# Causal masking of the shifted attention scores moved from a TensorE mask product to a GpSimd select on the exponentiated tile

A Trainium2 kernel in raw Bass, reviewed for correctness before it was run.

## The reference

~~~python
import numpy as np
import jax
import jax.numpy as jnp
def _softmax(x, axis=-1):
    return jax.nn.softmax(x, axis=axis)
def _gelu(x):
    return jax.nn.gelu(x, approximate=True)
def _silu(x):
    return jax.nn.silu(x)
def _sigmoid(x):
    return jax.nn.sigmoid(x)
def _layernorm(x, axis=-1, eps=1e-05):
    m = jnp.mean(x, axis=axis, keepdims=True)
    v = jnp.var(x, axis=axis, keepdims=True)
    return (x - m) / jnp.sqrt(v + eps)
def _scatter_add(tgt, idx, src, axis=0):
    return tgt.at[idx].add(src)
def _segment_sum(src, seg, n):
    return jax.ops.segment_sum(src, seg, n)
kernel_name = 'mk_seq_postln_d1_jaxref_r8_e421c1'
def setup_inputs(seed: int=0):
    np.random.seed(seed)
    _w = jnp.asarray
    def _L0_attn_setup():
        import jax, jax.numpy as jnp
        import numpy as np
        NEG_INF = -1e+30
        def rotary_pos_emb(x):
            B, T, H, D = x.shape
            exponents = (jnp.arange(0, D, 2)[:D // 2] // D).astype(jnp.float32)
            freqs = 1.0 / jnp.power(jnp.float32(1000.0), exponents)
            theta = jnp.arange(T, dtype=jnp.float32)[:, None] * freqs[None, :]
            cos = jnp.cos(theta)[None, :, None, :]
            sin = jnp.sin(theta)[None, :, None, :]
            xr = x.astype(jnp.float32).reshape(B, T, H, D // 2, 2)
            x0, x1 = (xr[..., 0], xr[..., 1])
            out = jnp.stack([x0 * cos - x1 * sin, x0 * sin + x1 * cos], axis=-1)
            return out.reshape(B, T, H, D).astype(x.dtype)
        def attention_fwd(x, wq, wk, wv, wo, n_heads=32):
            B, T, C = x.shape
            hd = C // n_heads
            xq = (x @ wq.T).reshape(B, T, n_heads, hd)
            xk = (x @ wk.T).reshape(B, T, n_heads, hd)
            xv = (x @ wv.T).reshape(B, T, n_heads, hd)
            xq = rotary_pos_emb(xq)
            xk = rotary_pos_emb(xk)
            scale = hd ** (-0.5)
            scores = jnp.einsum('bqhd,bkhd->bhqk', xq, xk) * scale
            causal = jnp.tril(jnp.ones((T, T), dtype=bool))
            scores = jnp.where(causal[None, None], scores, NEG_INF)
            probs = jax.nn.softmax(scores.astype(jnp.float32), axis=-1).astype(xq.dtype)
            out = jnp.einsum('bhqk,bkhd->bqhd', probs, xv).reshape(B, T, C)
            return out @ wo.T
        key = jax.random.key(seed)
        ks = jax.random.split(key, 5)
        B, T, C = (2, 256, 512)
        s = 0.02
        return {'x': jax.random.normal(ks[0], (B, T, C), jnp.float32), 'wq': jax.random.normal(ks[1], (C, C), jnp.float32) * s, 'wk': jax.random.normal(ks[2], (C, C), jnp.float32) * s, 'wv': jax.random.normal(ks[3], (C, C), jnp.float32) * s, 'wo': jax.random.normal(ks[4], (C, C), jnp.float32) * s}
    _L0_attn_in = _L0_attn_setup()
    def _L0_ffn_setup():
        import jax, jax.numpy as jnp
        import numpy as np
        HIDDEN = 512
        INTER = 1376
        def _ternary_quantize(w):
            scale = jnp.mean(jnp.abs(w))
            return jnp.clip(jnp.round(w / scale), -1.0, 1.0) * scale
        key = jax.random.key(seed)
        kx, kg, ku, kd = jax.random.split(key, 4)
        x = jax.random.normal(kx, (2, 256, HIDDEN), dtype=jnp.float32)
        w_gate = _ternary_quantize(jax.random.normal(kg, (INTER, HIDDEN), dtype=jnp.float32) * 0.02)
        w_up = _ternary_quantize(jax.random.normal(ku, (INTER, HIDDEN), dtype=jnp.float32) * 0.02)
        w_down = _ternary_quantize(jax.random.normal(kd, (HIDDEN, INTER), dtype=jnp.float32) * 0.02)
        return {'x': x, 'w_gate': w_gate, 'w_up': w_up, 'w_down': w_down}
    _L0_ffn_in = _L0_ffn_setup()
    _d = {'L0_attn_x': _L0_attn_in['x'], 'L0_attn_wq': _L0_attn_in['wq'], 'L0_attn_wk': _L0_attn_in['wk'], 'L0_attn_wv': _L0_attn_in['wv'], 'L0_attn_wo': _L0_attn_in['wo'], 'L0_ffn_w_gate': _L0_ffn_in['w_gate'], 'L0_ffn_w_up': _L0_ffn_in['w_up'], 'L0_ffn_w_down': _L0_ffn_in['w_down']}
    _x0 = _d['L0_attn_x']
    _d['L0_attn_x'] = jax.random.normal(jax.random.fold_in(jax.random.key(seed), 1), (4, 256, 512), dtype=_x0.dtype)
    del _x0
    return _d
def reference(L0_attn_x, L0_attn_wq, L0_attn_wk, L0_attn_wv, L0_attn_wo, L0_ffn_w_gate, L0_ffn_w_up, L0_ffn_w_down):
    def _L0_attn_ref(x, wq, wk, wv, wo):
        import jax, jax.numpy as jnp
        import numpy as np
        NEG_INF = -1e+30
        def rotary_pos_emb(x):
            B, T, H, D = x.shape
            exponents = (jnp.arange(0, D, 2)[:D // 2] // D).astype(jnp.float32)
            freqs = 1.0 / jnp.power(jnp.float32(1000.0), exponents)
            theta = jnp.arange(T, dtype=jnp.float32)[:, None] * freqs[None, :]
            cos = jnp.cos(theta)[None, :, None, :]
            sin = jnp.sin(theta)[None, :, None, :]
            xr = x.astype(jnp.float32).reshape(B, T, H, D // 2, 2)
            x0, x1 = (xr[..., 0], xr[..., 1])
            out = jnp.stack([x0 * cos - x1 * sin, x0 * sin + x1 * cos], axis=-1)
            return out.reshape(B, T, H, D).astype(x.dtype)
        def attention_fwd(x, wq, wk, wv, wo, n_heads=32):
            B, T, C = x.shape
            hd = C // n_heads
            xq = (x @ wq.T).reshape(B, T, n_heads, hd)
            xk = (x @ wk.T).reshape(B, T, n_heads, hd)
            xv = (x @ wv.T).reshape(B, T, n_heads, hd)
            xq = rotary_pos_emb(xq)
            xk = rotary_pos_emb(xk)
            scale = hd ** (-0.5)
            scores = jnp.einsum('bqhd,bkhd->bhqk', xq, xk) * scale
            causal = jnp.tril(jnp.ones((T, T), dtype=bool))
            scores = jnp.where(causal[None, None], scores, NEG_INF)
            probs = jax.nn.softmax(scores.astype(jnp.float32), axis=-1).astype(xq.dtype)
            out = jnp.einsum('bhqk,bkhd->bqhd', probs, xv).reshape(B, T, C)
            return out @ wo.T
        return attention_fwd(x, wq, wk, wv, wo)
    def _L0_ffn_ref(x, w_gate, w_up, w_down):
        import jax, jax.numpy as jnp
        import numpy as np
        HIDDEN = 512
        INTER = 1376
        def _ternary_quantize(w):
            scale = jnp.mean(jnp.abs(w))
            return jnp.clip(jnp.round(w / scale), -1.0, 1.0) * scale
        xf = x.astype(jnp.float32) / 128.0
        gate = jnp.einsum('bsh,ih->bsi', xf, w_gate)
        up = jnp.einsum('bsh,ih->bsi', xf, w_up)
        inter = jax.nn.silu(gate) * up
        inter_q = jnp.trunc(jnp.clip(inter * 128.0, -128.0, 127.0)).astype(jnp.int8)
        down = jnp.einsum('bsi,hi->bsh', inter_q.astype(jnp.float32), w_down)
        out = jnp.trunc(jnp.clip(down * 128.0, -128.0, 127.0)).astype(jnp.int8)
        return out
    x = L0_attn_x
    x = _layernorm(x + _L0_attn_ref(x, L0_attn_wq, L0_attn_wk, L0_attn_wv, L0_attn_wo), axis=-1)
    x = _layernorm(x + _L0_ffn_ref(x, L0_ffn_w_gate, L0_ffn_w_up, L0_ffn_w_down), axis=-1)
    return x
_drawn_inputs = setup_inputs
def setup_inputs(seed=0):
    import zlib
    import numpy as np
    out = dict(_drawn_inputs(seed))
    spreads = {}
    factors = {'L0_attn_wq': 8.0, 'L0_attn_wk': 7.902}
    for name, (base, spread) in spreads.items():
        noise = np.random.default_rng([zlib.crc32(name.encode()), seed]).standard_normal(out[name].shape)
        drawn = base * np.exp(spread * noise) if base else spread * noise
        out[name] = jnp.asarray(drawn.astype(out[name].dtype))
    for name, factor in factors.items():
        out[name] = (out[name] * factor).astype(out[name].dtype)
    return out
~~~

## The kernel before

This version passed the check below.

Parts that the change does not touch are left out, as marked.

~~~python
import concourse.bass as bass
from concourse import mybir
from contextlib import ExitStack
F32 = mybir.dt.float32
F32R = mybir.dt.float32r
BF16 = mybir.dt.bfloat16
ALU = mybir.AluOpType
ACT = mybir.ActivationFunctionType
P = 128
B, T, C, H, D = 4, 256, 512, 32, 16
INTER = 1376
NI = -(-INTER // P)
NT = T // P
NTT = B * NT
NC = C // P
SW = 3 * P
BIG = 1.0e30
HUGE = 3.0e38
SLOT = 8 * D
SROWS = 6 * D
QPAIR = 2
OCT = 8
PAIRS = H // QPAIR
OCTS = H // OCT
NP = B * PAIRS
NO = B * OCTS
NQ = NP // 2
MROWS = SROWS + 2 * OCT
Q_AT = (slice(0, 3), slice(3, 6, 2), slice(4, 5))
K_AT = (slice(2, 5), slice(1, 6, 4), slice(0, 1))
PIECE1, PIECE2 = 2, 5
QUARTER = 0.25
TO_HALVES = 2.0 ** 23 - 512
TO_WHOLES = 1024 - QUARTER
FROM_WHOLES = -(2.0 ** 23 + 512)
EPS = 1e-5
HALF = 512
NHALF = B * T // HALF
K_ID = 0
K_MASK = K_ID + P
K_ROT = K_MASK + 2 * P
K_HALF = K_ROT + 4 * NT
NK = K_HALF + 1
LAG_ST, LAG_PV, LAG_M = 7, 10, 5
STEPS = NP + LAG_PV - 1
R_PTS = 8
DENSE = [("proj", m, 0, (0, 1, 4, 5, 0, 1)[m], -1, 0) for m in range(6)] + [("proj", 4 + t, 1, 2 + t, -1, 0) for t in range(NT)]
TURN = []
# ... lines 49 to 64 left out
GU_STEPS = (3 * PAIRS - 1, 3 * PAIRS + 1, 3 * PAIRS + 8, 3 * PAIRS + 12)
EARLY = 2
# ... lines 67 to 72 left out
UNITS = [(0, c, 1) for c in range(NC)] + [(w, c, 2) for w in (1, 2, 3) for c in range(0, NC, 2)]
def layer(nc, xT, x, wqkvo, wgu, wd, consts, out):
    ctx = ExitStack()
    with ctx:
        def sb(name, shape, dt, where=ctx):
            return where.enter_context(nc.sbuf_tensor(name, shape, dt))
        K = sb("K", [P, NK], F32)
        ident = K[:, K_ID:K_ID + P]
        Y03 = sb("Y03", [P, 4 * C], F32)
        XH, XR, XL = [None] * 2, [None] * 2, [None] * 2
# ... lines 83 to 93 left out
        WQH = sb("WQH", [P, 3, NC, C], F32R, ph1)
        WQL = sb("WQL", [P, 3, NC, C], F32R, ph1)
        XH[0] = sb("XH0", [P, NC, T], F32R, ph1)
        with ExitStack() as phx:
            XR[0] = sb("XR0", [P, NC, T], F32, phx)
        XL[0] = sb("XL0", [P, NC, T], F32R, ph1)
        T1 = sb("T1", [P, 2, C], F32, ph1)
        RQ = sb("RQ", [P, 4, C], F32, ph1)
        QS = sb("QS", [P, 2, NT, H // 2 * P], BF16, ph1)
        QT = [sb(f"QT{o}", [P, 2, OCT, T], BF16, ph1) for o in range(OCTS)]
        with ExitStack() as ph0:
            w_raw = sb("w_raw", [P, 4, NC, C], F32, ph0)
        PTS = sb("PTS", [P, R_PTS, SW], F32, ph1)
        OT = sb("OT", [P, H // 4, T], F32, ph1)
        ON = sb("ON", [P, NT, C], F32, ph1)
        OH = sb("OH", [P, NC, T], F32R, ph1)
        OL = sb("OL", [P, NC, T], F32R, ph1)
        V = sb("V", [P, 2, NT, H, 32], F32, ph1)
        WOH = sb("WOH", [P, NC, C], F32R, ph1)
        WOL = sb("WOL", [P, NC, C], F32R, ph1)
        RES = sb("RES", [P, NT, C], F32, ph1)
        MT = sb("MT", [P, 2, T], BF16, ph1)
        MP = sb("MP", [P, 2, NT, 2, OCT], BF16, ph1)
        nb = sb("nb", [P, 2, NT, OCT], F32, ph1)
        identb = sb("identb", [P, NT, P], BF16, ph1)
        maskb = sb("maskb", [P, NT, P], BF16, ph1)
        SM = sb("SM", [P, 2, SW], BF16, ph1)
        rden = sb("rden", [P, 4, H // 2], F32, ph1)
        mv = sb("mv", [P, NT, 8], F32, ph1)
        st = sb("st", [P, NT, 6], F32, ph1)
        ph1.close()
        with ExitStack() as ph3:
            d_sb = sb("d_sb", [P, 2, C], F32, ph3)
            d_c = sb("d_c", [P, 2, C], F32, ph3)
            d_a = sb("d_a", [P, 2, C], F32, ph3)
            d_s = sb("d_s", [P, 2, C], F32, ph3)
            d_n = sb("d_n", [P, 2, 2, C], F32, ph3)
            z = sb("z", [P, 2, C], F32, ph3)
            o = sb("o", [P, 2, C], F32, ph3)
        NS = 4
        GH = sb("GH", [P, NS, 2 * NC * P], F32R)
        GL = sb("GL", [P, NS, 2 * NC * P], F32R)
        gu_raw = sb("gu_raw", [P, 2, 2 * NC * P], F32)
        YH = [sb("YH0", [P, NC, HALF], F32R)]
        YL = [sb("YL0", [P, NC, HALF], F32R)]
        f_sil = sb("f_sil", [P, EARLY, HALF], F32)
        f_v = sb("f_v", [P, 4, HALF], F32)
        wd_raw = sb("wd_raw", [P, 2, C], F32)
        f_c = sb("f_c", [P, HALF], F32)
        f_a = sb("f_a", [P, HALF], F32)
        f_s = sb("f_s", [P, HALF], F32)
        f_n = sb("f_n", [P, 2, HALF], F32)
        YH.append(sb("YH1", [P, NC, HALF], F32R))
        YL.append(sb("YL1", [P, NC, HALF], F32R))
        IQ = sb("IQ", [P, NI * B * T], F32R)
        DH = sb("DH", [P, NI, C], F32R)
        DL = sb("DL", [P, NI, C], F32R)
        bank = [ctx.enter_context(nc.psum_tensor(f"bank{i}", [P, 512], F32)) for i in range(4)]
        s_pair = ctx.enter_context(nc.psum_tensor("s_pair", [P, 2, 512], F32))
        st_pair = ctx.enter_context(nc.psum_tensor("st_pair", [P, 2, 512], F32))
        bank += [s_pair[:, 0, :], s_pair[:, 1, :], st_pair[:, 0, :], st_pair[:, 1, :]]
        bAV, bTR = bank[2], bank[3]
        bD, bG, bU = bank[2:4], bank[4:6], bank[6:8]
        names = """w_in0 w_in1 w_in2 w_in3 w_in4 w_in5 w_in6 w_in7 w_in8 w_in9 k_in x_in0 x_in1 x_in2 x_in3 xh0 xl0 xl1 xt_in0 xt_in1 xn_in gu_in0 gu_in1 wd_in0 wd_in1
                   ident mask pads v_init w_hi w_lo xh xl
                   proj vals t1 rope hi rest mid lo v_sb stk0 stk1 stk2 stk3 sc mx mp0 mp mt_t mt_c mq0 mq1 stt pr pv ot ob rd on oT oh ol yp
                   res ln_dve ln_var ln_rstd y_out yt yh yl
                   gu_hi gu_lo wd_hi wd_lo g_mm u_mm gu_out sil uv f_clip f_abs f_sgn f_whole iq
                   dn d_out o_clip o_abs o_sgn o_whole o_dve z_var z_rstd z_out stored0 stored1""".split()
        S = {n: ctx.enter_context(nc.semaphore("s_" + n)) for n in names}
        block = ctx.enter_context(nc.Block())
        def wait(eng, name, value):
            if not (isinstance(value, int) and value <= 0):
                eng.wait_ge(S[name], value)
        def slots(n, m, half, at):
            a, t = divmod(m, NT)
            return QS[:, a, t, :].rearrange("p (h k d) -> p h k d", k=8, d=D)[:, :, at, :]
        def rotated(m, half):
            heads = slice(half * (H // 2), (half + 1) * (H // 2))
            return RQ[:, m, :].rearrange("p (h o d) -> p h o d", o=1, d=D)[:, heads, :, :]
        @block.sync
        def _(sp):
            def load_xt(b):
                wait(sp, "proj", (b - 1) * 4)
                wait(sp, "vals", (b - 1) * NT)
                sp.dma_start(XR[b % 2][:, :, :], xT[b].rearrange("(c p) t -> p c t", p=P)).then_inc(S[f"xt_in{b % 2}"], 16)
            def load_xn(b):
                wait(sp, "y_out", b * NT)
                sp.dma_start(RES[:, :, :], x[b].rearrange("(t p) c -> p t c", p=P)).then_inc(S["xn_in"], 16)
            def stacks(k):
                b, o = divmod(k, OCTS)
                wait(sp, "stt", 4 * (k - OCTS) + 4)
                for a in range(2):
                    for t in range(NT):
                        sp.wait_ge(S["lo"], b * 8 + (o // 2) * 4 + a * NT + t + 1)
                        sp.dma_start_transpose(QT[o][:, a, :, t * P:(t + 1) * P],
                                               QS[:, a, t, (o % 2) * OCT * P:(o % 2 + 1) * OCT * P]).then_inc(S[f"stk{o}"], 16)
            def load_gu(i, slot):
                sp.wait_ge(S["vals"], NT * B)
                wait(sp, "gu_lo", i - 1)
                sp.dma_start(gu_raw[:, slot, :], wgu[bass.ds(i, 1)].rearrange("o p n -> p (o n)")).then_inc(S[f"gu_in{slot}"], 16)
# ... lines 195 to 240 left out
            for r in range(2):
                sp.wait_ge(S[f"stored{r}"], 16 * NTT // 2)
        @block.gpsimd
        def _(pool):
            for i in range(2):
                nc.gpsimd.memset(V[:, i, :, :, :], 0.0).then_inc(S["v_init"], 1)
                pool.wait_ge(S["v_init"], 2 * i + 1)
                nc.gpsimd.memset(V[:, i, :, :, D:D + 1], 1.0).then_inc(S["v_init"], 1)
            def split_gu(i, raw, slot):
                pool.wait_ge(S["gu_hi"], i + 1)
                nc.gpsimd.tensor_tensor(GL[:, slot, :], gu_raw[:, raw, :], GH[:, slot, :].bitcast(F32), ALU.subtract).then_inc(S["gu_lo"], 1)
            def split_wd(i, slot):
                pool.wait_ge(S["wd_hi"], i + 1)
                at = bass.ds(i, 1)
                nc.gpsimd.tensor_tensor(DL[:, at, :].rearrange("p o n -> p (o n)"), wd_raw[:, slot, :],
                                        DH[:, at, :].rearrange("p o n -> p (o n)").bitcast(F32), ALU.subtract).then_inc(S["wd_lo"], 1)
            def x_lo(n):
                pool.wait_ge(S["xh"], n)
                nc.gpsimd.tensor_tensor(XL[n % 2][:, :, :], XR[n % 2][:, :, :], XH[n % 2][:, :, :].bitcast(F32), ALU.subtract).then_inc(S["xl"], 1)
            def rest(n, half, m):
                pool.wait_ge(S["hi"], n * 8 + half * 4 + m + 1)
                nc.gpsimd.tensor_tensor(rotated(m, half), rotated(m, half), slots(n, m, half, slice(PIECE1, PIECE1 + 1)), ALU.subtract).then_inc(S["rest"], 1)
            def rstd(n, t):
                pool.wait_ge(S["ln_var"], n * NT + t + 1)
                nc.gpsimd.tensor_tensor(mv[:, t, 3:4], mv[:, t, 2:3], K[:, K_HALF:K_HALF + 1], ALU.pow).then_inc(S["ln_rstd"], 1)
            for m in range(4):
                rest(0, 0, m)
            for g in range(STEPS):
                b, s = divmod(g, PAIRS)
                if b < B:
                    for m in {1: [0], 2: [1], 3: [2], 4: [3]}.get(s, []):
                        rest(b, 1, m)
                if b + 1 < B:
                    for m in {9: [0], 10: [1], 11: [2], 12: [3]}.get(s, []):
                        rest(b + 1, 0, m)
                if b + 2 < B and s == 14:
                    x_lo(b + 2)
                if b > 1 and s in (0, 2):
                    rstd(b - 2, s // 2)
                if g in GU_STEPS:
                    i = GU_STEPS.index(g)
                    split_gu(i, i % 2, i)
            rstd(B - 1, 0)
            rstd(B - 1, 1)
            split_wd(0, 0)
            split_wd(1, 1)
            split_gu(4, 0, 0)
            split_wd(2, 0)
            split_gu(5, 1, 1)
            split_wd(3, 1)
            with pool.Fori(NS, NI - 3, 2) as i:
                for u in range(2):
                    split_gu(i + u + 2, u, u)
# ... lines 294 to 297 left out
            for t in range(NTT):
                pool.wait_ge(S["z_var"], t + 1)
                nc.gpsimd.tensor_tensor(mz[:, t % 2, 3:4], mz[:, t % 2, 2:3], K[:, K_HALF:K_HALF + 1], ALU.pow).then_inc(S["z_rstd"], 1)
        @block.scalar
        def _(act):
            def w_hi(u):
                w, c, n = UNITS[u]
                act.wait_ge(S[f"w_in{u}"], 16)
                nc.scalar.activation(WQH[:, w, c:c + n, :] if w < 3 else WOH[:, c:c + n, :], w_raw[:, w, c:c + n, :], ACT.Copy).then_inc(S["w_hi"], 1)
            def x_hi_first(c):
                act.wait_ge(S[f"x_in{c}"], 16)
                nc.scalar.activation(XH[0][:, c, :], XR[0][:, c, :], ACT.Copy).then_inc(S["xh0"], 1)
            def x_hi(n):
                act.wait_ge(S[f"xt_in{n % 2}"], (n + 1) // 2 * 16)
                wait(act, "proj", (n - 1) * 4)
                wait(act, "vals", (n - 1) * NT)
                nc.scalar.activation(XH[n % 2][:, :, :], XR[n % 2][:, :, :], ACT.Copy).then_inc(S["xh"], 1)
            def sine(n, m, at):
                a, t = divmod(m, NT)
                act.wait_ge(S["proj"], n * 4 + m + 1)
                wait(act, "rope", n * 4 + m - 1)
                sin = K[:, K_ROT + 4 * t + 2 * a + 1:K_ROT + 4 * t + 2 * a + 2]
                nc.scalar.activation(T1[:, m % 2, :], bank[at][:, :], ACT.Copy, scale=sin).then_inc(S["t1"], 1)
            def values(n, t, at):
                act.wait_ge(S["vals"], n * NT + t + 1)
                wait(act, "pv", (n - 1) * (H // 4))
                act.wait_ge(S["v_init"], 4)
                nc.scalar.activation(V[:, n % 2, t, :, 0:D], bank[at][:, :].rearrange("p (h d) -> p h d", d=D), ACT.Copy).then_inc(S["v_sb"], 1)
            def first_piece(n, half, m):
                act.wait_ge(S["rope"], n * 4 + m + 1)
                for i in range(2):
                    wait(act, f"stk{i}" if half else f"stk{2 + i}", 64 * (n + half))
                at = (Q_AT, K_AT)[m // NT][0]
                nc.scalar.activation(slots(n, m, half, at), rotated(m, half).broadcast_to((P, H // 2, 3, D)), ACT.Copy).then_inc(S["hi"], 1)
            def second_piece(n, half, m):
                act.wait_ge(S["rest"], n * 8 + half * 4 + m + 1)
                at = (Q_AT, K_AT)[m // NT][1]
                nc.scalar.activation(slots(n, m, half, at), rotated(m, half).broadcast_to((P, H // 2, 2, D)), ACT.Copy).then_inc(S["mid"], 1)
            def max_out(g):
                act.wait_ge(S["mt_t"], g + 1)
                wait(act, f"mq{g % 2}", 16 * (g // 2))
                nc.scalar.activation(MT[0:2 * OCT, g % 2, :], bAV[0:2 * OCT, T:T + P].bitcast(BF16), ACT.Copy).then_inc(S["mt_c"], 1)
                act.wait_ge(S["mt_c"], g + 1)
                act.dma_start(QT[g % OCTS][SROWS:MROWS, 0, :, :],
                              MT[0:2 * OCT, g % 2, :].rearrange("p (o t) -> p o t", o=1).broadcast_to((2 * OCT, OCT, T))).then_inc(S[f"mq{g % 2}"], 16)
            def exps(p):
                act.wait_ge(S["stt"], p + 1)
                wait(act, "pv", (2 * p - R_PTS) // 4 + 1)
                u = 2 * p % R_PTS
                nc.scalar.activation(PTS[:, u:u + 2, :], st_pair[:, :, 0:SW], ACT.Exp, scale=-1.0).then_inc(S["pr"], 1)
            def pv_out(q):
                act.wait_ge(S["pv"], q + 1)
                n, g = divmod(q, H // 4)
                wait(act, "ob", n * 4 - (NT if g < H // 8 else 0))
                nc.scalar.activation(OT[:, g, :], bAV[:, 0:T], ACT.Copy).then_inc(S["ot"], 1)
            def chan_hi(n, k):
                act.wait_ge(S["oT"], n * 2 + k + 1)
                wait(act, "yp", n * NT)
                nc.scalar.activation(OH[:, 2 * k:2 * k + 2, :], bTR[:, :].rearrange("p (c t) -> p c t", c=2), ACT.Copy).then_inc(S["oh"], 1)
            def y_hi(t, at):
                half, r = divmod(t, NTT // NHALF)
                act.wait_ge(S["yt"], t + 1)
                nc.scalar.activation(YH[half][:, :, r * P:(r + 1) * P], bank[at][:, :].rearrange("p (c t) -> p c t", c=NC), ACT.Copy).then_inc(S["yh"], 1)
            def evacuate(item):
                kind, n, b, at = item[:4]
# ... lines 363 to 368 left out
                elif kind == "gate":
                    act.wait_ge(S["g_mm"], n + 1)
                    act.wait_ge(S["lo"], 8 * B)
                    nc.scalar.activation(f_sil[:, n, :], bank[at][:, :], ACT.Copy).then_inc(S["gu_out"], 1)
                elif kind == "up":
                    act.wait_ge(S["u_mm"], n + 1)
                    for i in range(OCTS):
                        act.wait_ge(S[f"stk{i}"], 64 * B)
                    nc.scalar.activation(f_v[:, n, :], bank[at][:, :], ACT.Copy).then_inc(S["gu_out"], 1)
            def split_gu(i, raw, slot, used):
                act.wait_ge(S[f"gu_in{raw}"], (i - raw) * 8 + 16)
                wait(act, "u_mm", used)
                nc.scalar.activation(GH[:, slot, :], gu_raw[:, raw, :], ACT.Copy).then_inc(S["gu_hi"], 1)
            def split_wd(i, slot):
                act.wait_ge(S[f"wd_in{slot}"], (i - slot) * 8 + 16)
                nc.scalar.activation(DH[:, bass.ds(i, 1), :].rearrange("p o n -> p (o n)"), wd_raw[:, slot, :], ACT.Copy).then_inc(S["wd_hi"], 1)
            for c in range(NC):
                act.dma_start(w_raw[:, 0, c, :], wqkvo[0, c * P:(c + 1) * P]).then_inc(S[f"w_in{c}"], 16)
            for c in range(NC):
                x_hi_first(c)
                w_hi(c)
            w_hi(4)
            w_hi(5)
            act.wait_ge(S["k_in"], 16)
            for name, dst, at in (("ident", identb, K_ID), ("mask", maskb, K_MASK + P)):
                twice = K[:, at:at + P].rearrange("p (o k) -> p o k", o=1).broadcast_to((P, NT, P))
                nc.scalar.activation(dst[:, :, :], twice, ACT.Copy).then_inc(S[name], 1)
            sine(0, 0, DENSE[0][3])
            w_hi(6)
            first_piece(0, 0, 0)
            sine(0, 1, DENSE[1][3])
            w_hi(7)
            x_hi(1)
            first_piece(0, 0, 1)
            second_piece(0, 0, 0)
            sine(0, 2, DENSE[2][3])
            sine(0, 3, DENSE[3][3])
            second_piece(0, 0, 1)
            first_piece(0, 0, 2)
            first_piece(0, 0, 3)
            second_piece(0, 0, 2)
            second_piece(0, 0, 3)
            for t in range(NT):
                values(0, t, t)
            w_hi(8)
            w_hi(9)
            for t in range(NT):
                values(1, t, 2 + t)
# ... lines 417 to 494 left out
            for t in range(NTT):
                r = t % 2
                act.wait_ge(S["dn"], t + 1)
                if t >= 2:
                    act.wait_ge(S["o_clip"], t - 1)
                nc.scalar.activation(d_sb[:, r, :], bD[r][:, :], ACT.Copy, scale=128.0).then_inc(S["d_out"], 1)
                act.wait_ge(S["o_clip"], t + 1)
                nc.scalar.activation(d_a[:, r, :], d_c[:, r, :], ACT.Abs).then_inc(S["o_abs"], 1)
                nc.scalar.activation(d_s[:, r, :], d_c[:, r, :], ACT.Sign).then_inc(S["o_sgn"], 1)
        @block.vector
        def _(dve):
            def w_lo(u):
                w, c, n = UNITS[u]
                dve.wait_ge(S["w_hi"], u + 1)
                c = slice(c, c + n)
                hi, lo = (WQH[:, w, c, :], WQL[:, w, c, :]) if w < 3 else (WOH[:, c, :], WOL[:, c, :])
                nc.vector.tensor_tensor(lo, w_raw[:, w, c, :], hi.bitcast(F32), ALU.subtract).then_inc(S["w_lo"], 1)
            def rotate(n, m, at):
                a, t = divmod(m, NT)
                dve.wait_ge(S["t1"], n * 4 + m + 1)
                wait(dve, "lo", (n - 1) * 8 + 4 + m + 1)
                cos = K[:, K_ROT + 4 * t + 2 * a:K_ROT + 4 * t + 2 * a + 1]
                src = bank[at][:, :].rearrange("p (h e d) -> p h e d", e=2, d=D // 2)
# ... lines 518 to 521 left out
                nc.vector.scalar_tensor_tensor(out=dst[:, :, 1, :], in0=src[:, :, 1, :], scalar=cos, in1=sn[:, :, 0, :],
                                               op0=ALU.mult, op1=ALU.add).then_inc(S["rope"], 1)
            def third_piece(n, half, m):
                dve.wait_ge(S["mid"], n * 8 + half * 4 + m + 1)
                at = (Q_AT, K_AT)[m // NT][2]
                nc.vector.tensor_tensor(slots(n, m, half, at), rotated(m, half), slots(n, m, half, slice(PIECE2, PIECE2 + 1)), ALU.subtract).then_inc(S["lo"], 1)
            def maximum(p):
                dve.wait_ge(S["sc"], p + 1)
                g, u = divmod(2 * p, OCT)
                if u == 0:
                    wait(dve, "mp", g - 1)
                for half in range(2):
                    for t, cols in ((0, slice(0, P)), (1, slice(P, SW))):
                        above = K[:, K_MASK + P:K_MASK + 2 * P] if t == 0 else K[:, K_MASK:K_MASK + 2 * P]
                        last = nc.vector.tensor_tensor_reduce(out=SM[:, half, cols], in0=s_pair[:, half, cols], in1=above, scale=1.0, scalar=HUGE,
                                                              op0=ALU.add, op1=ALU.min, accum_out=nb[:, g % 2, t, u + half:u + half + 1])
                last.then_inc(S["mx"], 1)
            def max_pieces(g):
                dve.wait_ge(S["mx"], 4 * g + 4)
                wait(dve, "mt_t", g - 1)
                r = g % 2
                nc.vector.tensor_scalar(MP[:, r, :, 0, :], nb[:, r, :, :], -1.0, None, ALU.mult).then_inc(S["mp0"], 1)
                dve.wait_ge(S["mp0"], g + 1)
                nc.vector.scalar_tensor_tensor(out=MP[:, r, :, 1, :], in0=nb[:, r, :, :], scalar=-1.0, in1=MP[:, r, :, 0, :],
                                               op0=ALU.mult, op1=ALU.subtract).then_inc(S["mp"], 1)
            def normalise(n, u):
                half, t = divmod(u, NT)
                dve.wait_ge(S["ob"], n * 4 + u + 1)
                src = bTR[:, :].rearrange("p (h d) -> p h d", d=32)
                r = rden[:, u, :].rearrange("p (h o) -> p h o", o=1)
                nc.vector.reciprocal(r, src[:, :, D:D + 1]).then_inc(S["rd"], 1)
                wait(dve, "oT", n * 2)
                dve.wait_ge(S["rd"], n * 4 + u + 1)
                nc.vector.tensor_tensor(ON[:, t, half * (C // 2):(half + 1) * (C // 2)].rearrange("p (h d) -> p h d", d=D),
                                        src[:, :, 0:D], r.broadcast_to((P, H // 2, D)), ALU.mult).then_inc(S["on"], 1)
            def chan_lo(n, k):
                dve.wait_ge(S["oh"], n * 2 + k + 1)
                nc.vector.tensor_tensor(OL[:, 2 * k:2 * k + 2, :], bTR[:, :].rearrange("p (c t) -> p c t", c=2),
                                        OH[:, 2 * k:2 * k + 2, :].bitcast(F32), ALU.subtract).then_inc(S["ol"], 1)
            def residual(n, t, at):
                dve.wait_ge(S["xn_in"], n * 16 + 16)
                dve.wait_ge(S["yp"], n * NT + t + 1)
                nc.vector.tensor_tensor(RES[:, t, :], bank[at][:, :], RES[:, t, :], ALU.add).then_inc(S["res"], 1)
                dve.wait_ge(S["res"], n * NT + t + 1)
# ... lines 566 to 591 left out
            strips = QS[:, :, :, :].rearrange("p a t (h k) -> p (a t) h k", k=P)
            nc.vector.memset(strips[:, :, :, SROWS:P], 0.0).then_inc(S["pads"], 1)
            dve.wait_ge(S["pads"], 1)
            own = QS[:, 1, :, :].rearrange("p t (o h k) -> p t o h k", h=OCT, k=P)
            for h in range(OCT):
                last = nc.vector.memset(own[:, :, :, h, SROWS + h:SROWS + h + OCT + 1:OCT], 1.0)
            last.then_inc(S["pads"], 1)
            for c in range(NC):
                dve.wait_ge(S["xh0"], c + 1)
# ... lines 601 to 608 left out
            w_lo(7)
            dve.wait_ge(S["xh"], 1)
            nc.vector.tensor_tensor(XL[1][:, :, :], XR[1][:, :, :], XH[1][:, :, :].bitcast(F32), ALU.subtract).then_inc(S["xl1"], 1)
            third_piece(0, 0, 0)
# ... lines 613 to 709 left out
        def _(pe):
            def product(dst, c, ah, al, bh, bl):
                nc.tensor.matmul(dst, ah, bh, start=(c == 0), stop=False)
                nc.tensor.matmul(dst, ah, bl, start=False, stop=False)
# ... lines 714 to 724 left out
            def turn_free(item):
                if TURN.index(item):
                    wait_read(TURN[TURN.index(item) - 1])
            def weights_by_y(dst, slot, k, c, half):
                wh, wl = (m[:, slot, :].rearrange("p (k c n) -> p k c n", k=2, c=NC) for m in (GH, GL))
                return product(dst[:, :], c, wh[:, k, c, :], wl[:, k, c, :], YH[half][:, c, :], YL[half][:, c, :])
            def strips(dst, slot, k, which):
                for c in which:
                    last = weights_by_y(dst, slot, k, c, 0)
                return last
            def dense(item, c):
# ... lines 736 to 739 left out
                if what == "proj":
# ... lines 741 to 745 left out
                    elif c == 0:
                        pe.wait_ge(S["xl"], m - 1)
                    pe.wait_ge(S["w_lo"], c + 1 if w == 0 else NC + 2 * (w - 1) + c // 2 + 1)
                    tok = slice(t * P, (t + 1) * P)
                    last = product(dst[:, :], c, XH[m % 2][:, c, tok], XL[m % 2][:, c, tok], WQH[:, w, c, :], WQL[:, w, c, :])
                    done = "proj" if w < 2 else "vals"
                elif what == "outp":
                    if c == 0:
                        pe.wait_ge(S["w_lo"], NC + 6)
                        pe.wait_ge(S["ol"], m * 2 + 2)
                    tok = slice(n * P, (n + 1) * P)
                    last = product(dst[:, :], c, OH[:, c, tok], OL[:, c, tok], WOH[:, c, :], WOL[:, c, :])
# ... lines 758 to 769 left out
                if c == chunks(item) - 1:
                    last.then_inc(S[done], 1)
            def turn(item):
                what, n, m, _ = item
                turn_free(item)
                if what == "back":
                    half, t = divmod(n, NT)
                    groups = H // 8
                    pe.wait_ge(S["ot"], m * 2 * groups + (half + 1) * groups)
                    for g in range(groups):
                        last = nc.tensor.transpose(bTR[:, g * P:(g + 1) * P], OT[:, half * groups + g, t * P:(t + 1) * P], ident)
                    last.then_inc(S["ob"], 1)
                else:
                    pe.wait_ge(S["on"], m * 4 + 2 * (n + 1))
                    for i in range(2):
                        for t in range(NT):
                            last = nc.tensor.transpose(bTR[:, i * T + t * P:i * T + (t + 1) * P],
                                                       ON[:, t, (2 * n + i) * P:(2 * n + i + 1) * P], ident)
                    last.then_inc(S["oT"], 1)
            def maxima(g):
                pe.wait_ge(S["mp"], g + 1)
                if g == 0:
                    pe.wait_ge(S["v_sb"], 2 * NT)
                wait(pe, "ot", (4 * g + LAG_M - 1 - LAG_PV) // 2 + 1)
                for t in range(NT):
                    last = nc.tensor.transpose(bAV[0:2 * OCT, T + t * P // 2:T + (t + 1) * P // 2].bitcast(BF16),
                                               MP[:, g % 2, t, :, :].rearrange("p k h -> p (k h)"), identb[:, 0, :])
                last.then_inc(S["mt_t"], 1)
            def scores(p):
                b, j = divmod(p, PAIRS)
                o = j // 4
                if j % 4 == 0:
                    pe.wait_ge(S[f"stk{o}"], 64 * (b + 1))
                wait(pe, "mx", p)
                for half in range(2):
                    q = QT[o][0:SROWS, 0, (2 * j + half) % OCT, :]
                    k = QT[o][0:SROWS, 1, (2 * j + half) % OCT, :]
                    to = s_pair[:, half, :]
                    nc.tensor.matmul(to[:, 0:P], q[:, 0:P], k[:, 0:P], start=True, stop=True)
                    last = nc.tensor.matmul(to[:, P:SW], q[:, P:T], k[:, 0:T], start=True, stop=True)
                last.then_inc(S["sc"], 1)
            def shifted(p):
                b, j = divmod(p, PAIRS)
                g = p // 4
                if p % 4 == 0:
                    pe.wait_ge(S[f"mq{g % 2}"], 16 * (g // 2 + 1))
                wait(pe, "pr", p)
                for half in range(2):
                    q = QT[g % OCTS][0:MROWS, 0, (2 * j + half) % OCT, :]
                    k = QT[g % OCTS][0:MROWS, 1, (2 * j + half) % OCT, :]
                    to = st_pair[:, half, :]
                    nc.tensor.matmul(to[:, 0:T], maskb[:, 0, :], identb[:, :, :], start=True, stop=False)
                    nc.tensor.matmul(to[:, P:T], k[:, P:T], q[:, P:T], start=False, stop=False)
                    nc.tensor.matmul(to[:, 0:P], k[:, 0:P], q[:, 0:P], start=False, stop=True)
                    last = nc.tensor.matmul(to[:, T:SW], k[:, 0:P], q[:, P:T], start=True, stop=True)
                last.then_inc(S["stt"], 1)
            def pv(q):
                b, g = divmod(q, H // 4)
                wait(pe, "ot", q)
                wait(pe, "mt_c", min((2 * q + LAG_PV - LAG_M) // 4 + 1, NO))
                pe.wait_ge(S["pr"], 2 * q + 2)
                if g == 0:
                    pe.wait_ge(S["v_sb"], b * NT + NT)
                for key, to, blocks in ((0, slice(0, T), slice(0, 3, 2)), (1, slice(P, T), slice(1, 2))):
                    for r in range(4):
                        h = 4 * g + r
                        probs = PTS[:, h % R_PTS, :].rearrange("p (k q) -> p k q", q=P)[:, blocks, :]
                        last = nc.tensor.matmul(bAV[32 * r:32 * r + 32, to], V[:, b % 2, key, h, :], probs,
                                                start=(key == 0), stop=(key == 1))
                last.then_inc(S["pv"], 1)
            def gate(n, i, slot, half, bank):
                pe.wait_ge(S["gu_lo"], i + 1)
                if not (isinstance(n, int) and n < 4):
                    pe.wait_ge(S["sil"], n - 1)
                for c in range(NC):
                    last = weights_by_y(bG[bank], slot, 0, c, half)
                last.then_inc(S["g_mm"], 1)
            def up(n, slot, half, bank):
                if not (isinstance(n, int) and n < 4):
                    pe.wait_ge(S["uv"], n - 1)
                for c in range(NC):
                    last = weights_by_y(bU[bank], slot, 1, c, half)
                last.then_inc(S["u_mm"], 1)
            pe.wait_ge(S["v_init"], 2)
            for n in (16, 8):
                nc.tensor.matmul(st_pair[:, 0, 0:32 * n], V[:, 0, 0, 0:4, :], V[:, 0, 0, 0:n, :], start=True, stop=True)
            for w in range(2):
                for c in range(NC):
                    for item in DENSE[w * NT:(w + 1) * NT]:
                        dense(item, c)
            for item in DENSE[2 * NT:4 * NT]:
                for c in range(NC):
                    dense(item, c)
            pe.wait_ge(S["ident"], 1)
            pe.wait_ge(S["mask"], 1)
            for at in (2, 3):
                wait_read(DENSE[at])
            for g in range(STEPS):
                if g < NP:
                    scores(g)
                if LAG_M <= g <= NP + 1 and (g - LAG_M) % 4 == 0:
                    maxima((g - LAG_M) // 4)
                if LAG_ST <= g < NP + LAG_ST:
                    shifted(g - LAG_ST)
                if g >= LAG_PV and g % 2 == 0:
                    pv((g - LAG_PV) // 2)
                for item in DENSE:
                    k, n = g - item[4], item[5]
                    if item[4] >= 0 and 0 <= k < n:
                        for c in range(chunks(item) * k // n, chunks(item) * (k + 1) // n):
                            dense(item, c)
                for item in turned(g):
                    turn(item)
                if g == NP + 2:
                    pe.wait_ge(S["mx"], NP)
                    gate(2, 2, 2, 0, 0)
                if g == NP + LAG_ST:
                    pe.wait_ge(S["gu_lo"], 4)
                    strips(bG[1], 3, 0, (0, 1))
            strips(bG[1], 3, 0, (2, 3)).then_inc(S["g_mm"], 1)
            turn(TURN[-3])
            pe.wait_ge(S["pr"], NP)
            strips(bU[0], 2, 1, (0, 1))
            turn(TURN[-2])
# ... lines 894 to 914 left out
            for t in range(NTT):
                wait(pe, "d_out", t - 1)
                for i in range(NI):
# ... lines 918 to 927 left out
                    last = nc.tensor.matmul(bD[t % 2][:, :], a, DL[:, i, :], start=False, stop=(i == NI - 1))
                last.then_inc(S["dn"], 1)
def kernel(**inputs):
    import numpy as np
# ... lines 932 to 953 left out
    for name, v in (("xT", xs.transpose(0, 2, 1)), ("x", xs), ("wqkvo", wqkvo), ("wgu", gu), ("wd", wd), ("consts", k)):
        v = np.ascontiguousarray(v)
        arrays[name] = v
        args.append(nc.dram_tensor(name, v.shape, mybir.dt.from_np(v.dtype), kind="ExternalInput").ap())
    args.append(nc.dram_tensor("out", (B * T, C), F32, kind="ExternalOutput").ap())
# ... lines 959 to 962 left out
~~~

## The change

The change takes the causal mask out of the second score product. It drops the `maskb` matmul, merges the two products that share the stationary key block `k[:, 0:P]`, and lets ScalarE exponentiate the unmasked tile. GpSimd then zeroes the future keys of the two diagonal blocks in place with `affine_select`, and the value product waits on the new `tri` semaphore instead of `pr`. TensorE does two matmuls per head instead of four, and the mask tile and half of the identity tile leave SBUF.

~~~diff
--- before.py
+++ after.py
@@ -114,10 +114,9 @@
         RES = sb("RES", [P, NT, C], F32, ph1)
         MT = sb("MT", [P, 2, T], BF16, ph1)
         MP = sb("MP", [P, 2, NT, 2, OCT], BF16, ph1)
         nb = sb("nb", [P, 2, NT, OCT], F32, ph1)
-        identb = sb("identb", [P, NT, P], BF16, ph1)
-        maskb = sb("maskb", [P, NT, P], BF16, ph1)
+        identb = sb("identb", [P, P], BF16, ph1)
         SM = sb("SM", [P, 2, SW], BF16, ph1)
         rden = sb("rden", [P, 4, H // 2], F32, ph1)
         mv = sb("mv", [P, NT, 8], F32, ph1)
         st = sb("st", [P, NT, 6], F32, ph1)
@@ -154,10 +153,10 @@
         bank += [s_pair[:, 0, :], s_pair[:, 1, :], st_pair[:, 0, :], st_pair[:, 1, :]]
         bAV, bTR = bank[2], bank[3]
         bD, bG, bU = bank[2:4], bank[4:6], bank[6:8]
         names = """w_in0 w_in1 w_in2 w_in3 w_in4 w_in5 w_in6 w_in7 w_in8 w_in9 k_in x_in0 x_in1 x_in2 x_in3 xh0 xl0 xl1 xt_in0 xt_in1 xn_in gu_in0 gu_in1 wd_in0 wd_in1
-                   ident mask pads v_init w_hi w_lo xh xl
-                   proj vals t1 rope hi rest mid lo v_sb stk0 stk1 stk2 stk3 sc mx mp0 mp mt_t mt_c mq0 mq1 stt pr pv ot ob rd on oT oh ol yp
+                   ident pads v_init w_hi w_lo xh xl
+                   proj vals t1 rope hi rest mid lo v_sb stk0 stk1 stk2 stk3 sc mx mp0 mp mt_t mt_c mq0 mq1 stt pr tri pv ot ob rd on oT oh ol yp
                    res ln_dve ln_var ln_rstd y_out yt yh yl
                    gu_hi gu_lo wd_hi wd_lo g_mm u_mm gu_out sil uv f_clip f_abs f_sgn f_whole iq
                    dn d_out o_clip o_abs o_sgn o_whole o_dve z_var z_rstd z_out stored0 stored1""".split()
         S = {n: ctx.enter_context(nc.semaphore("s_" + n)) for n in names}
@@ -262,12 +261,19 @@
                 nc.gpsimd.tensor_tensor(rotated(m, half), rotated(m, half), slots(n, m, half, slice(PIECE1, PIECE1 + 1)), ALU.subtract).then_inc(S["rest"], 1)
             def rstd(n, t):
                 pool.wait_ge(S["ln_var"], n * NT + t + 1)
                 nc.gpsimd.tensor_tensor(mv[:, t, 3:4], mv[:, t, 2:3], K[:, K_HALF:K_HALF + 1], ALU.pow).then_inc(S["ln_rstd"], 1)
+            def triangle(p):
+                pool.wait_ge(S["pr"], p + 1)
+                u = 2 * p % R_PTS
+                own = PTS[:, u:u + 2, 0:T]
+                nc.gpsimd.affine_select(own, own, [[0, 2 * NT], [1, P]], ALU.is_ge, 0.0, base=0, channel_multiplier=-1).then_inc(S["tri"], 1)
             for m in range(4):
                 rest(0, 0, m)
             for g in range(STEPS):
                 b, s = divmod(g, PAIRS)
+                if LAG_ST <= g < NP + LAG_ST:
+                    triangle(g - LAG_ST)
                 if b < B:
                     for m in {1: [0], 2: [1], 3: [2], 4: [3]}.get(s, []):
                         rest(b, 1, m)
                 if b + 1 < B:
@@ -389,11 +395,9 @@
                 w_hi(c)
             w_hi(4)
             w_hi(5)
             act.wait_ge(S["k_in"], 16)
-            for name, dst, at in (("ident", identb, K_ID), ("mask", maskb, K_MASK + P)):
-                twice = K[:, at:at + P].rearrange("p (o k) -> p o k", o=1).broadcast_to((P, NT, P))
-                nc.scalar.activation(dst[:, :, :], twice, ACT.Copy).then_inc(S[name], 1)
+            nc.scalar.activation(identb[:, :], ident, ACT.Copy).then_inc(S["ident"], 1)
             sine(0, 0, DENSE[0][3])
             w_hi(6)
             first_piece(0, 0, 0)
             sine(0, 1, DENSE[1][3])
@@ -792,9 +796,9 @@
                     pe.wait_ge(S["v_sb"], 2 * NT)
                 wait(pe, "ot", (4 * g + LAG_M - 1 - LAG_PV) // 2 + 1)
                 for t in range(NT):
                     last = nc.tensor.transpose(bAV[0:2 * OCT, T + t * P // 2:T + (t + 1) * P // 2].bitcast(BF16),
-                                               MP[:, g % 2, t, :, :].rearrange("p k h -> p (k h)"), identb[:, 0, :])
+                                               MP[:, g % 2, t, :, :].rearrange("p k h -> p (k h)"), identb[:, :])
                 last.then_inc(S["mt_t"], 1)
             def scores(p):
                 b, j = divmod(p, PAIRS)
                 o = j // 4
@@ -817,18 +821,16 @@
                 for half in range(2):
                     q = QT[g % OCTS][0:MROWS, 0, (2 * j + half) % OCT, :]
                     k = QT[g % OCTS][0:MROWS, 1, (2 * j + half) % OCT, :]
                     to = st_pair[:, half, :]
-                    nc.tensor.matmul(to[:, 0:T], maskb[:, 0, :], identb[:, :, :], start=True, stop=False)
-                    nc.tensor.matmul(to[:, P:T], k[:, P:T], q[:, P:T], start=False, stop=False)
-                    nc.tensor.matmul(to[:, 0:P], k[:, 0:P], q[:, 0:P], start=False, stop=True)
-                    last = nc.tensor.matmul(to[:, T:SW], k[:, 0:P], q[:, P:T], start=True, stop=True)
+                    nc.tensor.matmul(to[:, 0:SW].rearrange("p (k q) -> p k q", q=P)[:, 0:3:2, :], k[:, 0:P], q[:, 0:T], start=True, stop=True)
+                    last = nc.tensor.matmul(to[:, P:T], k[:, P:T], q[:, P:T], start=True, stop=True)
                 last.then_inc(S["stt"], 1)
             def pv(q):
                 b, g = divmod(q, H // 4)
                 wait(pe, "ot", q)
                 wait(pe, "mt_c", min((2 * q + LAG_PV - LAG_M) // 4 + 1, NO))
-                pe.wait_ge(S["pr"], 2 * q + 2)
+                pe.wait_ge(S["tri"], 2 * q + 2)
                 if g == 0:
                     pe.wait_ge(S["v_sb"], b * NT + NT)
                 for key, to, blocks in ((0, slice(0, T), slice(0, 3, 2)), (1, slice(P, T), slice(1, 2))):
                     for r in range(4):
@@ -860,9 +862,8 @@
             for item in DENSE[2 * NT:4 * NT]:
                 for c in range(NC):
                     dense(item, c)
             pe.wait_ge(S["ident"], 1)
-            pe.wait_ge(S["mask"], 1)
             for at in (2, 3):
                 wait_read(DENSE[at])
             for g in range(STEPS):
                 if g < NP:
~~~

## The check

The check is the build for the chip, then a run in the instruction-level simulator with its race detector on. The run must end, and the outputs must be finite and agree with the reference within bounds. The ways it can end:

A. it passes
B. a data race: two accesses to the same memory (SBUF, PSUM or DRAM) that nothing orders, a PSUM bank conflict among them
C. a semaphore race: a wait that different increments can meet, or an increment or clear that is not ordered with a wait and can change what the wait sees
D. deadlock or hang: instructions wait on each other for ever, whether the build finds the cycle, the simulator stops, or the run times out
E. NaN or inf turns up in an output or on the way
F. wrong values: finite, but they differ from the reference by more than the check allows
G. a read of memory that was never written or still holds another tile's data, or an access out of bounds
H. the build refuses the kernel: no space, an operand or instruction that the hardware rules do not allow, or a check of the builder such as low-precision accumulation
I. the chip stops the program with an error

## The review, before the run

**PTS ordering.** `exps(p)` writes `PTS[:, u:u + 2, :]` and raises `pr`. `triangle(p)` waits `pr >= p + 1`, rewrites columns 0:T in place and raises `tri`. `pv(q)` reads pairs 2q and 2q+1 behind `pe.wait_ge(S["tri"], 2 * q + 2)`. Columns T:SW are written only by ScalarE, and `pr` then `tri` orders them too. Reuse is guarded by `wait(act, "pv", (2 * p - R_PTS) // 4 + 1)`, which names the `pv` that consumed pair p-4. That `pv` already waited for the Pool write. Safe.

**Counts.** `triangle` runs for g = 7..70, giving p = 0..63 and 64 increments. The last `pv`, q = 31, needs 64. `mask` loses its single visible producer and consumer together.

**PSUM and shapes.** Viewing 384 columns as three blocks and taking `0:3:2` sends q[0:128] to block 0 and q[128:256] to block 2. Block 1 is key block 1 against query block 1. `pv` reads exactly that layout. Both matmuls use `start=True` in one bank, but they write disjoint columns and nothing accumulates afterwards. The Trainium skill's PSUM page says the start flag clears bits, not data. `wait(pe, "pr", p)` still protects `st_pair`.

**Mask sense.** Partition is key and free index is query. The affine value is q − key, kept when it is at least 0. The `[[0, 2 * NT], [1, P]]` pattern covers 4×128 = 512 elements, equal to the 2×256 view. The two factorisations differ, so the builder could object, although the element order agrees.

**SBUF movement.** Dropping 768 bytes moves `SM` down. By offset within the phase-1 region, `DL` ends near 186 KiB and `SM` now starts near 185.5 KiB, so the last `DL` row overlaps `SM`. Pool's late `split_wd` follows `triangle(63)`. That chains through `pr`, `stt`, `mq1`, `mt_c`, `mt_t` and `mp` to `mx >= 64`, so every DVE write of `SM` is finished. `rden`, `mv` and `st` stay above the overlap.

**Deadlock.** `pv` at PE step g needs `tri >= g - 8`, which is Pool step g-2. Pool therefore has room for `rest`, `rstd`, `x_lo` and `split_gu` between triangles. Through `tri`, a `rstd` at step G first blocks PE at G+4, while the layer-norm inputs should come from earlier PE steps. `split_gu(0)` at 47 already had to precede the batch-3 second-half `rest` calls, so its load cannot sit behind `stacks(14)`. One case is not closed. If ScalarE issued `second_piece` before the `exps` for which the same Pool step's triangle waits, the two would lock. That loop is not shown. The prologue spacing suggests later placement, and `rest` for batch 0's second half precedes the first triangle.

**Numerics: the place that deserves least trust.** `maximum` still takes the row extremum over causal keys only, so allowed entries stay at or below 1 after Exp. Future keys now reach Exp unmasked with s_j − rowmax positive. Scaled weights give q and k elements a deviation near 3.6, hence scores near 13. Row 0 is worst, because its maximum is the single score s00.

Given q, the difference has deviation √2·3.235·χ16. The chance that any of 127 future keys exceeds s00 by more than 88.7 is about 1.2e-3 per head and batch. Over 128 such rows that is about 15 percent, and row 1 adds little. The typical largest difference is about 77, where Exp is about 1e33 and finite. Row 128 competes with 129 allowed keys and is harmless. `affine_select` replaces the excess with 0.0 before `pv`, so finite large values do not matter. An inf in the scratch tile would be erased from the output but could still be reported on the way.

`identb` is filled once and read only by `maxima`. GpSimd touches SBUF only.

A 0.60, B 0.03, C 0.01, D 0.08, E 0.17, F 0.03, G 0.01, H 0.06, I 0.01

Forecast: A

## The result

The version produced NaN or inf.

~~~text
NonfiniteError: dt.float32@st_pair_set:[[1024, 128], [512, 2], [1, 384]]_acted has 55 nonfinite elements, 0.055948893229166664%
~~~

## Why

The fault is that future keys reach Exp with no bound. Before the change, `shifted` opened each head's diagonal blocks with `nc.tensor.matmul(to[:, 0:T], maskb[:, 0, :], identb[:, :, :], start=True, stop=False)`, and the score products accumulated on top. Every future entry then held the large mask constant. With `scale=-1.0` in `exps`, its exponential was zero.

The change deletes that matmul. `st_pair` now holds the row extremum minus the raw score at every position, and `exps` takes `ACT.Exp` of its negative over `st_pair[:, :, 0:SW]`.

The shift does not bound those positions. `maximum` adds the mask before reducing, so the extremum covers allowed keys only. Allowed entries therefore stay near or below 1 after Exp. A future entry becomes exp(score − row maximum), whose exponent can be any positive number. For query 0 the maximum is one score alone. Above about 88.7, a float32 exponential overflows.

The message fits this. Its pattern, 128 partitions by 2 by 384, is the input of that activation: 98304 elements. 55 of 98304 is 0.05595 percent, the figure printed. The operands that remain are those of the version that passed, and allowed entries are bounded, so the 55 should be overflows at future keys. The message prints no positions, so this is an inference.

The order of events decides the failure. `shifted(p)` raises `stt`, `exps(p)` writes the tile and raises `pr`, and only then does `triangle(p)` replace future keys with 0.0. The check stops at the activation's result, before Pool can overwrite it. `triangle` could remove the values from what `pv` reads, but not from what Exp produces.

No repair is shown. The smallest one supported is to mask before Exp again. It restores `maskb` and the two-copy `identb` with the ScalarE loop that fills both, the `identb[:, 0, :]` in `maxima`, the `mask` semaphore with its wait, and the four-matmul form of `shifted`. Those lines passed. It cures the cause, since future entries again exponentiate to zero. `triangle` and `tri` are then redundant, and once both are taken out `pv` can wait on `pr`. Restored on top of the other changed lines, this is not run.

Another candidate keeps the two-matmul form and clamps the exponent before Exp, since an allowed entry never needs one much above zero. It is not run, and it costs an extra pass over PSUM. Shifting by the maximum over all keys is not a repair: an early row's allowed terms could then all underflow to zero.

Nothing in the message points to the merged matmul with its `0:3:2` view, the smaller `identb`, the `tri` counts or the moved SBUF addresses. Whether they would pass by themselves is not shown, since the run stopped first.

The evidence does not settle which head pair failed, or why so many elements did. Fifty-five overflows in one two-head tile are far more than independent Gaussian scores with a deviation near 13 suggest. One possible reason is in the reference. `L0_attn_x` is redrawn from `jax.random.fold_in(jax.random.key(seed), 1)`, while `wq` uses `ks[1]` of a split of the same key. If the JAX version in use makes those keys and their leading draws coincide, rows of `x` in the first two batches are scaled rows of `wq`. One q element then reaches about 0.16 × 512 ≈ 82 instead of about 3.6, and that head's scores have a deviation near 73. This is not run.

## On a chip

Nothing shown settles whether the output would suffer. By the code, the overflowed positions are the future keys that `affine_select` replaces with 0.0 before `pv` reads them, so a true select would keep them out of what `pv` multiplies. The Trainium skill's page "ScalarE activation tables: per-element evaluation and per-set limits" says that an input at or above a function's high threshold goes to a saturation cubic, but gives no value for Exp. What Exp returns there on silicon, and how the select treats an inf on silicon, appear in no page or run.

## The review in hindsight

The review found the cause and chose another letter. It wrote "Future keys now reach Exp unmasked with s_j − rowmax positive" and "An inf in the scratch tile would be erased from the output but could still be reported on the way", then gave E 0.17.

The step that went wrong is "Over 128 such rows that is about 15 percent", with "The typical largest difference is about 77". Both rest on q and k elements being independent Gaussians with a deviation near 3.6, which was never checked against how the inputs are drawn. Fifty-five overflows in one tile do not fit that model.

Even by its own numbers, a typical 77 against a limit of 88.7 is no margin. No line of code bounds the exponent: the deleted mask matmul was the bound, and `triangle` comes after Exp. The reference also scales `wq` by 8.0 and `wk` by 7.902, which sharpens the scores. It draws `x` and `wq` from keys derived from one seed, by `fold_in(…, 1)` and `ks[1]`, which was reason to doubt independence.

The ordering, count and layout traces agree with the message as far as it goes: no fault of those kinds was reported before the run stopped at the nonfinite tile.

## What to carry to other kernels

When a mask moves from before an exponential to after it, ask what bounds the exponent at the masked positions. A maximum taken over the allowed keys bounds only the allowed keys, and the first causal rows have almost no keys to take it over. A later select to zero does not help where intermediate results are checked for finiteness. Look for a line of code that gives the bound; an estimate that assumes independent inputs and lands near the overflow limit does not replace one.
